# A change to a kernel

A Trainium2 kernel in raw Bass. Each change is traced through the code before it is run; then its result is given, and at the end why.

## The inputs

From the reference program:

~~~python
kernel_name = 'mk_xattn_ffn_d2_seqx_r4_a445f1'
~~~

The reference program's inputs, by name, type and shape:

~~~text
x: float32 [16, 128, 256]
ctx_1024: float32 [16, 128, 256]
mask_BxS2_if1: int32 [16, 128]
L0_xattn_igate_w: float32 [8, 768]
L0_xattn_igate_b: float32 [8]
L0_xattn_fgate_w: float32 [8, 768]
L0_xattn_fgate_b: float32 [8]
L0_xattn_ln_scale: float32 [256]
L0_ffn_w_gate: int32 [768, 256]
L0_ffn_w_up: int32 [768, 256]
L0_ffn_w_down: int32 [256, 768]
L1_xattn_W: float32 [256, 256]
L1_xattn_diagonal: float32 [256]
L1_ffn_w1_w: float32 [1024, 256]
L1_ffn_w1_s: float32 [1024]
L1_ffn_w2_w: float32 [1024, 256]
L1_ffn_w2_s: float32 [1024]
L1_ffn_h1_w: float32 [1024, 1024]
L1_ffn_h1_s: float32 [1024]
L1_ffn_h2_w: float32 [1024, 1024]
L1_ffn_h2_s: float32 [1024]
L1_ffn_w3_w: float32 [256, 1024]
L1_ffn_w3_s: float32 [256]
~~~

## The kernel

This version passes the check below. Parts that the changes do not touch are left out, as marked.

~~~python
from contextlib import ExitStack
import concourse.bass as bass
from concourse import mybir
from concourse.alu_op_type import AluOpType as ALU
ACT = mybir.ActivationFunctionType
F32 = mybir.dt.float32
F32R = mybir.dt.float32r
BF16 = mybir.dt.bfloat16
I32 = mybir.dt.int32
U16 = mybir.dt.uint16
AX = mybir.AxisListType
P = 128
NB, S, D = 16, 128, 256
NH, DH = 8, 32
KD = D // P
Q = 4
G = NB // Q
GT = Q * S
HB = 768
MB = HB // P
HD = 1024
MD = HD // P
VW = DH + 1
PVW = 3 * VW
UN = 2 * Q
RA = 3 + 3 * Q
MOVES = 16 * 6
MASKED = 1e30
BIG = 3e38
SCALE_B = 1.0 / 127.0
RS_DH = float(DH) ** -0.5
NEG = -10000.0
EXP_ONLY, EXP_AND_LN, SILU = 0, 6, 18
EPS = 1e-6
CONSTS = 16 * 10
NRAW = 2 * G
W_ALL = 2 * KD * HD + MD * D + 2 * MD * HD
# ... lines 38 to 41 left out
FLAG_BUFS = 4
FLAG_ITEMS = G * FLAG_BUFS
FLAG_W = W_ALL // FLAG_ITEMS
RING = 2
ITEMS_G = 3 * MD + 2
class Chain:
    def __init__(self, eng, sem, per, index):
        self.eng, self.sem, self.per, self.base, self.n = eng, sem, per, index * per, 0
    def step(self, ins):
        ins.then_inc(self.sem, 1)
        self.n += 1
    def settle(self):
        self.eng.wait_ge(self.sem, self.base + self.n)
    def settle_apart(self):
        self.settle()
        self.eng.sem_inc(self.sem, 1)
        self.n += 1
    def start_apart(self):
        self.eng.sem_inc(self.sem, 1)
        self.n += 1
    def end(self):
        assert self.n == self.per, (self.n, self.per)
def two_layers(nc, x_in, ctx_in, ctxT_in, mask_in, gw_in, gb_in, lns_in, l0gu_in, l0d_in, xaw_in, diag_in,
               w_all_in, s_cols_in, s3_in, ident_in, tri_in, ones_rows_in, out):
    es = ExitStack()
    base = [(nc.sbuf_base + 63) // 64 * 64]
    sizes = {F32: 4, F32R: 4, I32: 4, BF16: 2, U16: 2}
    def place(at, name, shape, dt):
        n = sizes[dt]
        for d in shape[1:]:
            n *= d
        t = nc.alloc_sbuf_tensor_at(name, shape, dt, offset=at[0])
        at[0] += (n + 31) // 32 * 32
        return t
    def sem(name):
        return es.enter_context(nc.semaphore(name))
    with es:
# ... lines 79 to 91 left out
        assert rawd_at[0] <= base[0]
        xT = place(base, "xT", [P, 2, 2, KD, GT], F32R)
        xn = place(base, "xn", [P, Q, D], F32)
        stage_at = [base[0]]
        stage = place(base, "stage", [P, 2, HD], F32)
        kstC = place([stage_at[0]], "kstC", [P, 2, KD, GT], F32)
        silD = place(stage_at, "silD", [P, 2, GT], F32)
        h32 = place(stage_at, "h32", [P, 2, GT], F32)
        xaw = place(base, "xaw", [P, 2, KD, D], F32R)
        idf = place(base, "idf", [P, P], F32)
        idb = place(base, "idb", [P, P], BF16)
        tri = place(base, "tri", [P, Q, S], BF16)
        lns = place(base, "lns", [P, D], F32)
        s3 = place(base, "s3", [P, D], F32)
        st6 = place(base, "st6", [P, Q, 6], F32)
        mv = place(base, "mv", [P, Q, 2], F32)
        ve = place(base, "ve", [P, Q], F32)
        rstd = place(base, "rstd", [P, Q], F32)
        mhalf = place(base, "mhalf", [P, Q], F32)
        h6 = place(base, "h6", [P, 6], F32)
        hmv = place(base, "hmv", [P, 2, 2], F32)
        hve = place(base, "hve", [P, 2], F32)
        hrs = place(base, "hrs", [P, 2], F32)
        hnm = place(base, "hnm", [P, 2], F32)
        hnb = place(base, "hnb", [P, 2], F32)
        mone = place(base, "mone", [P, 1], F32)
        scol = place(base, "scol", [P, 4, MD], F32)
        diag = place(base, "diag", [P, KD], F32)
        facc = place(base, "facc", [P, 2 * G + FLAG_ITEMS], F32)
        fsum = place(base, "fsum", [P, 2], F32)
        onec = place(base, "onec", [P, 1], F32)
# ... lines 123 to 134 left out
        V = place(r1, "V", [P, 2, Q, NH + 2, VW], F32)
# ... lines 136 to 158 left out
        a3 = [r2b[0]]
# ... lines 160 to 162 left out
        NR = NH * Q
        gi = place(a3, "gi", [NR, S], F32)
        gf = place(a3, "gf", [NR, S], F32)
        gb = place(a3, "gb", [NR, 2], F32)
        fab = place(a3, "fab", [NR, S], F32)
        fmn = place(a3, "fmn", [NR, S], F32)
        fl = place(a3, "fl", [NR, S], F32)
        one_r = place(a3, "one_r", [NR, S], F32)
        cs = place(a3, "cs", [NR, S], F32)
        Z = place(a3, "Z", [NR, 2, S], F32)
        zr = place(a3, "zr", [NR, 2, S], F32)
        zp = place(a3, "zp", [NR, 3, 2, S], BF16)
        Er = place(a3, "Er", [NR, S], F32)
        ET = place(a3, "ET", [P, 2, NR], F32)
        hm = place(a3, "hm", [P, 2, NH, DH], F32)
        graw = place(a3, "graw", [P, 3 * KD, 2 * NH], F32)
        gsum = place(a3, "gsum", [P, KD, 2 * NH], F32)
        assert a3[0] <= nc.sbuf_usable_end, a3[0]
        b3 = [r2b[0]]
        hB = place(b3, "hB", [P, 2, MB, GT], F32R)
        silB = place(b3, "silB", [P, 2, GT], F32)
        hfB = place(b3, "hfB", [P, 2, GT], F32)
        assert b3[0] <= nc.sbuf_usable_end, b3[0]
        ps = es.enter_context(nc.psum_tensor("ps", [P, 8, GT], F32))
        TR, EX, QK, PV = 0, 2, 4, 6
        GB, UB, OB = 2, 4, 6
        PJ, SCB, ATB = 2, 4, 5
# ... lines 190 to 204 left out
        def tr_bank(c):
            return ps[:, TR + c, :]
        def move_rows(sp, u):
            for part in range(3):
                sp.dma_start(Rr[part:part + 1, u, :, :, :, :], zp[:, part, 0, :]).then_inc(s["z_moved"], 16)
                sp.dma_start(Lr[3 + part * Q:3 + part * Q + Q, u, :, :, :], zp[:, part, 1, :])\
                    .then_inc(s["z_moved"], 16)
        block = es.enter_context(nc.Block())
        @block.sync
        def _(sp):
            sp.dma_start(x[:, 0:Q, :], x_in[0:Q].rearrange("b s d -> s b d")).then_inc(s["x_first"], 16)
            sp.dma_start(idf[:, :], ident_in).then_inc(s["ident_ld"], 16)
            sp.dma_start(kstA[:, :, :], ctxT_in[:, :, 0:GT]).then_inc(ctxT_ld[0], 16)
            sp.dma_start(graw[:, :, :], gw_in).then_inc(s["gw_ld"], 16)
            sp.dma_start(x[:, Q:2 * Q, :], x_in[Q:2 * Q].rearrange("b s d -> s b d")).then_inc(s["x_second"], 16)
# ... lines 220 to 228 left out
            sp.wait_ge(s["klo_done"], 1)
            sp.dma_start(kstA[:, :, :], ctxT_in[:, :, GT:2 * GT]).then_inc(ctxT_ld[1], 16)
            sp.wait_ge(s["const_set"], 3)
            def values(g, u):
                for q in range(Q):
                    sp.dma_start(V[:, u, q, 0:NH, 0:DH],
                                 ctx_in[Q * g + q].rearrange("t (h d) -> t h d", d=DH)).then_inc(v_ld[u], 16)
            def queries_in(g, u, q):
                if q == 0:
                    sp.wait_ge(s["xlo_done"], KD * (g + 1))
                    sp.wait_ge(s["xhi_done"], KD * (g + 1))
                sp.wait_ge(s["qk_done"], UN * g + 2 * q + 2)
                for j in range(Q):
                    sp.dma_start(Qb[DH * j:DH * j + DH, q % 2, :, :, j, :].bitcast(F32),
                                 xT[DH * j:DH * j + DH, u, :, :, q * S:(q + 1) * S].bitcast(F32))\
                        .then_inc(qb_ld[q % 2], 16)
            def gates_in(g):
                sp.wait_ge(s["gate_copied"], g + 1)
                sp.dma_start(gi[:, :], gsb[0:NH, :].rearrange("h (q t) -> h q t", q=Q)).then_inc(s["gate_moved"], 16)
                sp.dma_start(gf[:, :], gsb[NH:2 * NH, :].rearrange("h (q t) -> h q t", q=Q))\
                    .then_inc(s["gate_moved"], 16)
            def lead_in(g, u):
                values(g, u)
                queries_in(g, u, 0)
                sp.wait_ge(s["z_ready"], g + 1)
                move_rows(sp, u)
                queries_in(g, u, 1)
# ... lines 256 to 275 left out
                    if u == 0:
                        lead_in(gn, 1 - u)
                    else:
                        with sp.If(i < 1):
                            lead_in(gn, 1 - u)
            for u in range(2):
                sp.dma_start(kstC[:, u, :, :], ctxT_in[:, :, u * GT:(u + 1) * GT]).then_inc(ctxT_ld[u], 16)
            sp.wait_ge(s["flag_sums"], 1)
            sp.wait_ge(s["pv_done"], NB + 2)
            with sp.Fori(0, G) as g:
                for m in range(FLAG_BUFS):
                    sp.wait_ge(s["flag_used"], FLAG_BUFS * g + m + 1)
                    sp.dma_start(looked[:, m, :], w_all_in[:, bass.ds((FLAG_BUFS * g + m) * FLAG_W, FLAG_W)])\
                        .then_inc(flag_ld[m], 16)
            with sp.Fori(0, 2) as i:
                for u in range(2):
# ... lines 292 to 294 left out
                    for q in range(Q):
                        sp.dma_start(V[:, u, q, 0:NH, 0:DH],
                                     ctx_in[Q * g + q].rearrange("t (h d) -> t h d", d=DH))\
                            .then_inc(v_ld[u], 16)
# ... lines 299 to 311 left out
                    def block_in(dst, src):
                        nonlocal n
                        if n < RING:
                            sp.wait_ge(s["d_out"], Q * g + 1)
                        else:
                            sp.wait_ge(s["d_pre"], 3 * MD * g + n - RING + 1)
                        sp.dma_start(dst, src).then_inc(ring_ld[n % RING], 16)
                        n += 1
# ... lines 320 to 330 left out
        def _(pool):
            own = [0]
            def step(ins):
                ins.then_inc(s["pool_own"], 1)
                own[0] += 1
            def settle():
                pool.wait_ge(s["pool_own"], own[0])
            pool.sem_inc(s["xA_done"], 2)
            step(nc.gpsimd.memset(mhalf[:, :], -0.5))
            step(nc.gpsimd.memset(mone[:, :], -1.0))
            step(nc.gpsimd.memset(gw[:, :, :, :].bitcast(F32), 0.0))
            nc.gpsimd.memset(Qb[:, 0, :, :, :, :].bitcast(F32), 0.0).then_inc(s["const_set"], 1)
            pool.wait_ge(s["gw_ld"], 16)
            step(nc.gpsimd.tensor_tensor(gsum[:, :, :], graw[:, KD:2 * KD, :], graw[:, 2 * KD:3 * KD, :], ALU.add))
            settle()
            W = 2 * NH
            step(nc.gpsimd.tensor_copy(gw[:, 0, 0:KD, 0:W], graw[:, 0:KD, :]))
            step(nc.gpsimd.tensor_copy(gw[:, 0, KD:2 * KD, 0:W], gsum[:, :, :]))
            settle()
            nc.gpsimd.tensor_tensor(gw[:, 1, 0:KD, 0:W], graw[:, 0:KD, :], gw[:, 0, 0:KD, 0:W], ALU.subtract)\
# ... lines 351 to 353 left out
            def inv_root(n):
                pool.wait_ge(s["mv_ready"], n + 1)
                nc.gpsimd.tensor_tensor(rstd[:, :], ve[:, :], mhalf[:, :], ALU.pow).then_inc(s["rstd_ready"], 1)
            def k_lo(n, kst, u):
                pool.wait_ge(s["khi_done"], n + 1)
                nc.gpsimd.tensor_tensor(kT[:, u, 1, :, :], kst, kT[:, u, 0, :, :], ALU.subtract)\
                    .then_inc(s["klo_done"], 1)
# ... lines 361 to 365 left out
            def pieces(i, u):
                gu = (slice(None), bass.ds(i, 1), u)
                pool.dma_start(l0[:, 0, bass.ds(i, 1), u, :], l0gu_in[gu]).then_inc(s["hi_ld"], 16)
                pool.dma_start(rawgu[:, bass.ds(i, 1), u, :], l0gu_in[gu]).then_inc(s["hi_ld"], 16)
                if u == 0:
                    pool.dma_start(xaw[:, 0, bass.ds(i, 1), :], xaw_in[:, bass.ds(i, 1), :]).then_inc(s["hi_ld"], 16)
                    pool.dma_start(rawx[:, bass.ds(i, 1), :], xaw_in[:, bass.ds(i, 1), :]).then_inc(s["hi_ld"], 16)
                else:
                    m = bass.ds(i * (MB // 2), MB // 2)
                    pool.dma_start(l0d[:, 0, m, :], l0d_in[:, m, :]).then_inc(s["hi_ld"], 16)
                    pool.dma_start(rawd[:, bass.ds(i, 1), :, :].rearrange("p a m w -> p (a m) w"), l0d_in[:, m, :])\
                        .then_inc(s["hi_ld"], 16)
            pieces(0, 0)
            def lows(i, u):
                nc.gpsimd.tensor_tensor(l0[:, 1, bass.ds(i, 1), u, :], rawgu[:, bass.ds(i, 1), u, :],
                                        l0[:, 0, bass.ds(i, 1), u, :], ALU.subtract).then_inc(s["l0_lo"], 1)
                if u == 0:
                    nc.gpsimd.tensor_tensor(xaw[:, 1, bass.ds(i, 1), :], rawx[:, bass.ds(i, 1), :],
                                            xaw[:, 0, bass.ds(i, 1), :], ALU.subtract).then_inc(s["l0_lo"], 1)
                else:
                    m = bass.ds(i * (MB // 2), MB // 2)
                    nc.gpsimd.tensor_tensor(l0d[:, 1, m, :], rawd[:, bass.ds(i, 1), :, :],
                                            l0d[:, 0, m, :], ALU.subtract).then_inc(s["l0_lo"], 1)
            def h_root(b, par):
                pool.wait_ge(s["hstat_ready"], b + 1)
                c = slice(par, par + 1)
                nc.gpsimd.tensor_tensor(hnm[:, c], hmv[:, par, 0:1], mone[:, :], ALU.mult).then_inc(s["root_own"], 1)
                nc.gpsimd.tensor_tensor(hrs[:, c], hve[:, c], mhalf[:, 0:1], ALU.pow).then_inc(s["root_own"], 1)
                pool.wait_ge(s["root_own"], 2 * b + 2)
                nc.gpsimd.tensor_tensor(hnb[:, c], hnm[:, c], hrs[:, c], ALU.mult).then_inc(s["hrs_ready"], 1)
            def h_add(b, par):
                h = hm[:, par, :, :].rearrange("p h d -> p (h d)")
                pool.wait_ge(s["hn_done"], b + 1)
                nc.gpsimd.tensor_tensor(h, h, lns[:, :], ALU.mult).then_inc(s["scaled"], 1)
                pool.wait_ge(s["scaled"], b + 1)
                pool.sem_inc(s["pool_x"], 1)
                nc.gpsimd.tensor_tensor(x[:, b, :], x[:, b, :], h, ALU.add).then_inc(s["xA_done"], 1)
            with pool.Fori(0, 2) as i:
                for u in range(2):
                    g = 2 * i + u
                    gn = g + 1 if u == 0 else G // 2
                    b0 = Q * g
                    if u == 0:
                        with pool.If(i > 0):
                            h_root(2 * Q - 1, 1)
                            k_lo(G - 1, kstA[:, :, :], 1)
                            h_add(2 * Q - 2, 0)
                    else:
                        h_root(b0 - 1, 1)
                        with pool.If(i < 1):
                            k_lo(2, kstA[:, :, :], 0)
                        h_add(b0 - 2, 0)
                    h_root(b0, 0)
                    if u == 0:
                        inv_root(g + 2)
                        with pool.If(i > 0):
                            h_add(2 * Q - 1, 1)
                    else:
                        with pool.If(i < 1):
                            inv_root(3)
                        h_add(b0 - 1, 1)
                    pool.wait_ge(s["hi_ld"], 64 * (g + 1))
                    lows(i, u)
                    h_root(b0 + 1, 1)
                    h_add(b0, 0)
                    if u == 0:
                        pieces(i, 1)
                    else:
                        with pool.If(i < 1):
                            pieces(1, 0)
                    h_root(b0 + 2, 0)
                    h_add(b0 + 1, 1)
            h_root(NB - 1, 1)
            h_add(NB - 2, 0)
            h_add(NB - 1, 1)
            inv_root(G + 1)
            pool.wait_ge(s["xA_done"], NB + 2)
            for u in range(2):
                k_lo(G + u, kstC[:, u, :, :], u)
            for k in range(MD):
                pool.dma_start(h1[:, k, :], w_all_in[:, SEC_H1 + k * HD:SEC_H1 + (k + 1) * HD])\
                    .then_inc(s["h1_ld"], 16)
            with pool.Fori(0, G) as g:
                inv_root(g + G + 2)
            pool.wait_ge(s["flag_sums"], 2)
            pool.dma_start(w1[:, :, :], w_all_in[:, SEC_W1:SEC_W2].rearrange("p (k f) -> p k f", k=KD))\
                .then_inc(s["w_ld"], 16)
            pool.dma_start(w2[:, :, :], w_all_in[:, SEC_W2:SEC_W3].rearrange("p (k f) -> p k f", k=KD))\
                .then_inc(s["w_ld"], 16)
            pool.dma_start(w3[:, :, :], w_all_in[:, SEC_W3:SEC_H1].rearrange("p (k f) -> p k f", k=MD))\
                .then_inc(s["w_ld"], 16)
# ... lines 457 to 471 left out
            with pool.Fori(0, 2) as i:
                for u in range(2):
# ... lines 474 to 480 left out
                    for q in range(Q):
                        pool.wait_ge(s["xD_done"], 2 + Q * g + q + 1)
                        pool.dma_start(out[Q * g + q], x[:, Q * g + q, :]).then_inc(s["out_done"], 16)
            pool.wait_ge(s["out_done"], 16 * NB)
        @block.tensor
        def _(pe):
# ... lines 487 to 491 left out
            def turn_x(n, first=False):
                pe.wait_ge(s["xn_ready"], n + 1)
                if not first:
                    pe.wait_ge(s["xlo_done"], KD * n)
                for c in range(KD):
                    for q in range(Q):
                        last = nc.tensor.transpose(ps[:, TR + c, q * S:(q + 1) * S], xn[:, q, c * P:(c + 1) * P],
                                                   idf[:, :])
                last.then_inc(s["tr_done"], 1)
            def three(o, lhs, rhs, first, last, weight_moves=False):
                mm(o, lhs(0), rhs(0), start=first, stop=False)
                mm(o, lhs(0), rhs(1), start=False, stop=False)
                return mm(o, lhs(1), rhs(0), start=False, stop=last)
            def two(o, lhs, rhs, first, last, weight_moves=False):
                mm(o, lhs(0), rhs(0), start=first, stop=False)
                if weight_moves:
                    return mm(o, lhs(1), rhs(0), start=False, stop=last)
                return mm(o, lhs(0), rhs(1), start=False, stop=last)
            def gates(g, u):
                pe.wait_ge(s["klo_done"], g + 1)
                pe.wait_ge(s["xlo_done"], KD * (g + 1))
                for c in range(2 * KD):
                    src = (lambda p, c=c: xT[:, u, p, c, :]) if c < KD else (lambda p, c=c: kT[:, u, p, c - KD, :])
                    last = three(tr_bank(0), lambda p, c=c: gw[:, p, c, :], src, c == 0, c == 2 * KD - 1)
                last.then_inc(s["gate_done"], 1)
            def turn_e(g):
                pe.wait_ge(s["er_ready"], g + 1)
                pe.sem_inc(s["pe_own"], 1)
                nc.tensor.transpose(ps[:, TR + 1, 0:NR], Er[:, :], idf[0:NR, 0:NR]).then_inc(s["er_turned"], 1)
            def expo(g, u, k):
                q, quad = k // 2, k % 2
                n = UN * g + k
                if k == 0:
                    pe.wait_ge(s["z_moved"], MOVES * (g + 1))
                pe.wait_ge(s["d_ready"], n + 1)
                mm(ps[:, EX + quad, :], Lr[:, u, quad, q, :], Rr[:, u, :, quad, q, :],
                   start=True, stop=False)
                mm(ps[:, EX + quad, :], idb[:, :], tri[:, :, :], start=False, stop=True)\
                    .then_inc(s["expo_done"], 1)
            def qk(g, u, k):
                q, quad = k // 2, k % 2
                n = UN * g + k
                if quad == 0:
                    pe.wait_ge(qb_ld[q % 2], 64 * (2 * g + q // 2 + 1))
                pe.wait_ge(s["c_ready"], n + 1)
                three(ps[:, QK + quad, :], lambda p: kT[:, u, p, quad, q * S:(q + 1) * S],
                      lambda p: Qb[:, q % 2, p, quad, :, :], True, True).then_inc(s["qk_done"], 1)
            def pv(b, par, nth, q):
                if q == 0:
                    pe.wait_ge(v_ld[par], 16 * Q * nth)
                pe.wait_ge(s["pv_used"], b + 1)
                for quad in range(2):
                    pe.wait_ge(s["c_ready"], 2 * b + quad + 3)
                    for j in range(Q):
                        h = Q * quad + j
                        last = mm(ps[:, PV + quad, j * PVW:(j + 1) * PVW], Cts[q % 2][:, quad, j, :],
                                  V[:, par, q, h:h + 3, :], start=True, stop=True)
                last.then_inc(s["pv_done"], 1)
# ... lines 550 to 579 left out
                    def ahead():
                        pe.wait_ge(s["gate_copied"], gn + 1)
                        pe.wait_ge(s["et_ready"], gn + 1)
                        turn_x(g + 2 if u == 0 else 3)
# ... lines 584 to 590 left out
            pv(NB - 1, 1, 2, Q - 1)
            pe.wait_ge(s["pv_used"], NB + 1)
            pe.wait_ge(s["l0_lo"], NRAW)
            pe.wait_ge(s["flag_ready"], 1)
# ... lines 595 to 612 left out
                        def down(q, ks):
                            for k in ks:
                                if q == 0:
                                    pe.wait_ge(s["hlo_ready"], MB * g + k + 3)
                                last = by(ps[:, OB + q % 2, 0:D], lambda p: hB[:, p, k, q * S:(q + 1) * S],
                                          lambda p: l0d[:, p, k, :], k == 0, k == MB - 1, weight_moves=True)
                            if k == MB - 1:
                                last.then_inc(s["down_done"], 1)
# ... lines 621 to 631 left out
            with pe.Else():
                stage_b(False)
            pe.wait_ge(s["xB_done"], NB + 2)
            def keys(g, u):
                pe.wait_ge(s["klo_done"], G + g + 1)
                for m in range(KD):
                    pe.wait_ge(s["qrc_done"], KD * g + m + 1)
                    for c in range(KD):
                        last = three(ps[:, PJ + m, :], lambda p: xaw[:, p, c, m * P:(m + 1) * P],
                                     lambda p: kT[:, u, p, c, :], c == 0, c == KD - 1)
                    last.then_inc(s["kr_done"], 1)
            def queries(g, u):
                pe.wait_ge(s["xlo_done"], KD * (2 * G + g + 1))
                for m in range(KD):
                    pe.wait_ge(s["krc_done"], KD * g + m + 1)
                    for c in range(KD):
                        last = three(ps[:, PJ + m, :], lambda p: xaw[:, p, c, m * P:(m + 1) * P],
                                     lambda p: xT[:, u, p, c, :], c == 0, c == KD - 1)
                    last.then_inc(s["qr_done"], 1)
# ... lines 651 to 655 left out
            with pe.Fori(0, 2) as i:
                for u in range(2):
# ... lines 658 to 678 left out
                    for q in range(Q):
                        mm(ps[:, OB + q // 2, (q % 2) * D:(q % 2 + 1) * D].rearrange("p (h d) -> p h d", d=DH),
                           alT[:, q, :], V[:, u, q, 0:NH, 0:DH], start=True, stop=True).then_inc(s["av_done"], 1)
            pe.wait_ge(s["xC_done"], NB + 2)
            pe.wait_ge(s["w_ld"], 48)
            pe.wait_ge(s["h1_ld"], 16 * MD)
            pe.wait_ge(s["h2_ld"], 16 * MD)
            def wide(o, lhs, rhs, k, n_k, general):
                for p in range(2):
                    a, b = lhs(k, p), rhs(k, p)
                    if general:
                        a, b = a.bitcast(F32), b.bitcast(F32)
                    last = mm(o, a, b, start=(k == 0 and p == 0), stop=(k == n_k - 1 and p == 1))
                return last
# ... lines 693 to 699 left out
                        def block_wait():
                            if general:
                                pe.wait_ge(ring_ld[item % RING], 16 * ((ITEMS_G // RING) * g + item // RING + 1))
                        def block_free(last, name):
                            nonlocal item
                            last.then_inc(s[name], 1)
                            item += 1
# ... lines 707 to 767 left out
        def _(act):
# ... lines 769 to 773 left out
            def x_hi(n, par):
                for c in range(KD):
                    act.wait_ge(s["tr_done"], n + 1)
                    fn(xT[:, par, 0, c, :], tr_bank(c), ACT.Copy).then_inc(s["xhi_done"], 1)
            def k_hi(nth, kst, par):
                act.wait_ge(ctxT_ld[par], 16 * nth)
                fn(kT[:, par, 0, :, :], kst, ACT.Copy).then_inc(s["khi_done"], 1)
            def gate_copy(g):
                act.wait_ge(s["gate_done"], g + 1)
                fn(gsb[:, :], ps[0:2 * NH, TR, :], ACT.Copy).then_inc(s["gate_copied"], 1)
            def log_part(g):
                act.wait_ge(s["ab_ready"], g + 1)
                fn(fl[:, :], fab[:, :], ACT.Exp, scale=-1.0).then_inc(s["act_own"], 1)
                act.wait_ge(s["act_own"], g + 1)
                fn(fl[:, :], fl[:, :], ACT.Ln, bias=1.0).then_inc(s["ln_ready"], 1)
            def floor_part(g):
                act.wait_ge(s["ncs_ready"], g + 1)
                fn(Er[:, :], Er[:, :], ACT.Exp).then_inc(s["er_ready"], 1)
            def low_sum(view, to, name):
                low = view.bitcast(U16).rearrange("p (w a) -> p w a", a=2)[:, :, 0:1]
                fn(view.rearrange("p (w a) -> p w a", a=1), low, ACT.Copy, accum_out=to).then_inc(s[name], 1)
            def table_set(n):
                nc.scalar.add_instruction(mybir.InstLoadActFuncSet(name=nc.get_next_instruction_name(),
                                                                   engine=mybir.EngineType.Activation,
                                                                   act_func_set_id=n))
            def h_scale(b, par):
                h = hm[:, par, :, :].rearrange("p h d -> p (h d)")
                act.wait_ge(s["hrs_ready"], b + 1)
                fn(h, h, ACT.Identity, bias=hnb[:, par:par + 1], scale=hrs[:, par:par + 1]).then_inc(s["hn_done"], 1)
            table_set(EXP_AND_LN)
            k_hi(1, kstA[:, :, :], 0)
# ... lines 805 to 810 left out
            with act.Fori(0, 2) as i:
                for u in range(2):
# ... lines 813 to 815 left out
                    for k in range(UN):
# ... lines 817 to 820 left out
                        fn(Dt[:, quad, :, :], ps[:, EX + quad, :].rearrange("p (j t) -> p j t", j=Q), ACT.Exp,
                           scale=-1.0).then_inc(s["d_ready"], 1)
                        if k == 0:
                            if u == 0:
                                with act.If(i > 0):
                                    k_hi(2, kstA[:, :, :], 1)
                                    h_scale(2 * Q - 2, 0)
                            else:
                                h_scale(Q * g - 2, 0)
                                more(lambda: k_hi(2, kstA[:, :, :], 0))
                        if k == 2:
                            if u == 0:
                                with act.If(i > 0):
                                    h_scale(2 * Q - 1, 1)
                            else:
                                h_scale(Q * g - 1, 1)
                        if k in (4, 6):
                            h_scale(Q * g + k // 2 - 2, k // 2 % 2)
                        if k == 1:
                            more(lambda: gate_copy(gn))
                        if k == 3:
                            more(lambda: log_part(gn))
                        if k == 4:
                            more(lambda: floor_part(gn))
# ... lines 845 to 851 left out
                            if u == 0:
                                x_hi(g + 2, u)
                            else:
                                more(lambda: x_hi(3, u))
            act.wait_ge(s["raw_seen"], G + G // 2)
            fn(facc[:, 0:2 * G], facc[:, 0:2 * G], ACT.Copy, accum_out=fsum[:, 0:1]).then_inc(s["flag_sums"], 1)
            h_scale(NB - 2, 0)
            act.wait_ge(s["qk_done"], UN * G + 4)
            for u in range(2):
                k_hi(3, kstC[:, u, :, :], u)
            h_scale(NB - 1, 1)
            table_set(SILU)
            act.wait_ge(s["xA_done"], NB + 2)
            def look(g, m):
                act.wait_ge(flag_ld[m], 16 * (g + 1))
                low_sum(looked[:, m, :], facc[:, bass.ds(FLAG_BUFS * g + m + 2 * G, 1)], "flag_used")
            with act.Fori(0, 2) as i:
                for u in range(2):
                    g = 2 * i + u
# ... lines 871 to 882 left out
                            look(g, m // 2)
                    x_hi(G + g + 1, 1 - u)
                    look(g, 2)
                    look(g, 3)
            act.wait_ge(s["flag_used"], FLAG_ITEMS + FLAG_BUFS)
            fn(facc[:, 2 * G:], facc[:, 2 * G:], ACT.Copy, accum_out=fsum[:, 1:2]).then_inc(s["flag_sums"], 1)
            def relu_keys(g):
                for m in range(KD):
                    act.wait_ge(s["kr_done"], KD * g + m + 1)
                    fn(kr[:, m, :], ps[:, PJ + m, :], ACT.Relu).then_inc(s["krc_done"], 1)
            table_set(EXP_ONLY)
            act.wait_ge(s["down_done"], NB)
            relu_keys(0)
            with act.Fori(0, 2) as i:
# ... lines 897 to 908 left out
            table_set(SILU)
            act.wait_ge(s["av_done"], NB + 2 * Q)
            with act.Fori(0, 2) as i:
                for u in range(2):
# ... lines 913 to 938 left out
        def _(dve):
# ... lines 940 to 952 left out
            dve.sem_inc(s["d_lo"], 2)
            def x_stats(n, b0):
                ch = Chain(dve, s["dve_prep"], 2 * Q + 1, n)
                for q in range(Q):
                    ch.step(v.bn_stats(st6[:, q, :], x[:, b0 + q, :]))
                ch.settle_apart()
                for q in range(Q):
                    ch.step(v.bn_aggr(mv[:, q, :], st6[:, q, :]))
                ch.settle()
                ch.end()
                v.tensor_scalar(ve[:, :], mv[:, :, 1], 1e-5, None, ALU.add).then_inc(s["mv_ready"], 1)
            def x_norm(n, b0):
                dve.wait_ge(s["rstd_ready"], n + 1)
                for q in range(Q):
                    last = v.tensor_scalar(xn[:, q, :], x[:, b0 + q, :], mv[:, q, 0:1], rstd[:, q:q + 1],
                                           ALU.subtract, ALU.mult)
                last.then_inc(s["xn_ready"], 1)
            def x_lo(n, par):
                for c in range(KD):
                    dve.wait_ge(s["xhi_done"], KD * n + c + 1)
                    v.tensor_tensor(xT[:, par, 1, c, :], tr_bank(c), xT[:, par, 0, c, :], ALU.subtract)\
                        .then_inc(s["xlo_done"], 1)
            A2 = 9
            def gate_a(g):
                dve.wait_ge(s["gate_moved"], 32 * (g + 1))
                ch = Chain(dve, s["dve_a2"], A2, g)
                ch.step(v.tensor_scalar(fmn[:, :], gf[:, :], gb[:, 1:2], None, ALU.add))
                ch.settle()
                v.scalar_tensor_tensor(out=fab[:, :], in0=fmn[:, :], scalar=-1.0, in1=fmn[:, :], op0=ALU.mult,
                                       op1=ALU.max).then_inc(s["ab_ready"], 1)
                return ch
            def gate_b(g, ch):
                dve.wait_ge(s["ln_ready"], g + 1)
                ch.settle()
                ch.step(v.scalar_tensor_tensor(out=fl[:, :], in0=fmn[:, :], scalar=0.0, in1=fl[:, :],
                                               op0=ALU.min, op1=ALU.subtract))
                ch.settle()
                ch.step(v.tensor_tensor_scan(cs[:, :], one_r[:, :], fl[:, :], 0.0, ALU.mult, ALU.add))
                ch.settle()
                ch.step(v.scalar_tensor_tensor(out=Z[:, 1, :], in0=gi[:, :], scalar=gb[:, 0:1], in1=cs[:, :],
                                               op0=ALU.add, op1=ALU.subtract))
                ch.settle()
                ch.step(v.tensor_scalar(Z[:, 1, :], Z[:, 1, :], -1.0, None, ALU.mult))
                ch.settle()
                ch.step(v.tensor_tensor_scan(Z[:, 0, :], Z[:, 1, :], Z[:, 1, :], BIG, ALU.min, ALU.min))
                ch.settle()
                v.tensor_tensor(Er[:, :], Z[:, 0, :], cs[:, :], ALU.subtract).then_inc(s["ncs_ready"], 1)
            def gate_c(g, ch):
                ch.step(v.tensor_copy(zp[:, 0, :, :], Z[:, :, :]))
                ch.settle()
                ch.step(v.tensor_tensor(zr[:, :, :], Z[:, :, :], zp[:, 0, :, :], ALU.subtract))
                ch.settle()
                ch.step(v.tensor_copy(zp[:, 1, :, :], zr[:, :, :]))
                ch.settle()
                v.tensor_tensor(zp[:, 2, :, :], zr[:, :, :], zp[:, 1, :, :], ALU.subtract).then_inc(s["z_ready"], 1)
                ch.end()
            def floor_copy(g, par):
                dve.wait_ge(s["er_turned"], g + 1)
                v.tensor_scalar(ET[:, par, :], ps[:, TR + 1, 0:NR], EPS, None, ALU.add).then_inc(s["et_ready"], 1)
            def weigh(g, k):
                n, q, quad = UN * g + k, k // 2, k % 2
                dve.wait_ge(s["d_ready"], n + 3)
                dve.wait_ge(s["qk_done"], n + 5)
                dve.wait_ge(s["pv_done"], Q * g + q + 1)
                v.scalar_tensor_tensor(out=Cts[q % 2][:, quad, :, :].rearrange("p j t -> p (j t)"),
                                       in0=ps[:, QK + quad, :], scalar=RS_DH,
                                       in1=Dt[:, quad, :, :].rearrange("p j t -> p (j t)"),
                                       op0=ALU.mult, op1=ALU.mult).then_inc(s["c_ready"], 1)
            def finish(b, par, q):
                ch = Chain(dve, s["dve_unit"], 7, b)
                pvb = ps[:, PV:PV + 2, 0:Q * PVW].rearrange("p a (j w) -> p a j w", j=Q)
                floor = ET[:, par, :].rearrange("p (j a q) -> p a j q", a=2, q=Q)[:, :, :, q]
                flat = hm[:, q % 2, :, :].rearrange("p h d -> p (h d)")
                dve.wait_ge(s["pv_done"], b + 3)
                ch.step(v.tensor_scalar(den[:, 0, :, :], pvb[:, :, :, DH], -1.0, EPS, ALU.mult, ALU.add))
                ch.step(v.scalar_tensor_tensor(out=den[:, 1, :, :], in0=pvb[:, :, :, DH], scalar=EPS, in1=floor,
                                               op0=ALU.add, op1=ALU.max))
                ch.settle()
                ch.step(v.tensor_tensor(den[:, 1, :, :], den[:, 0, :, :], den[:, 1, :, :], ALU.max))
                ch.settle()
                ch.step(v.reciprocal(den[:, 2, :, :], den[:, 1, :, :]))
                ch.settle()
                dve.wait_ge(s["xA_done"], b + 1)
                v.tensor_tensor(hm[:, q % 2, :, :].rearrange("p (a j) d -> p a j d", a=2), pvb[:, :, :, 0:DH],
                                den[:, 2, :, :].rearrange("p a (j o) -> p a j o", o=1).to_broadcast([P, 2, Q, DH]),
                                ALU.mult).then_inc(s["pv_used"], 1)
                dve.wait_ge(s["pv_used"], b + 2)
                ch.step(v.bn_stats(h6[:, :], flat))
                ch.settle_apart()
                ch.step(v.bn_aggr(hmv[:, q % 2, :], h6[:, :]))
                ch.settle()
                v.tensor_scalar(hve[:, q % 2:q % 2 + 1], hmv[:, q % 2, 1:2], 1e-5, None, ALU.add)\
                    .then_inc(s["hstat_ready"], 1)
                ch.end()
            v.memset(one_r[:, :], 1.0)
            v.memset(onec[:, :], 1.0)
            v.memset(facc[:, :], 0.0)
            v.memset(Qb[:, 1, :, :, :, :].bitcast(F32), 0.0).then_inc(s["const_set"], 1)
# ... lines 1051 to 1067 left out
            with dve.Fori(0, 2) as i:
                for u in range(2):
# ... lines 1070 to 1075 left out
                    for q in range(Q):
# ... lines 1077 to 1080 left out
                            def close():
                                finish(last, 1 - u, Q - 1)
                            before(close)
                        if q == 1:
                            more(lambda: state.update(ch=gate_a(gn)))
                            finish(b - 1, u, q - 1)
                            more(lambda: gate_b(gn, state["ch"]))
                            if u == 0:
                                dve.wait_ge(s["xA_done"], 2 * g + 2)
                                x_stats(g + 2, 8 - 8 * i)
                            else:
                                more(lambda: x_stats(3, 3 * Q))
                        if q == 2:
                            more(lambda: gate_c(gn, state["ch"]))
                            finish(b - 1, u, q - 1)
# ... lines 1096 to 1103 left out
                                x_lo(g + 2, u)
                            else:
                                more(lambda: x_lo(3, u))
            dve.wait_ge(s["flag_tot"], 1)
            v.tensor_scalar(fint[:, 0:1], ps[0:1, EX, 0:1], 0.0, None, ALU.is_gt).then_inc(s["flag_ready"], 1)
            finish(NB - 1, 1, Q - 1)
            dve.wait_ge(s["xA_done"], NB + 2)
            with dve.Fori(0, 2) as i:
                for u in range(2):
                    g = 2 * i + u
                    gn = g + 1 if u == 0 else G // 2
                    b1 = Q * (g + 1) if u == 0 else 8 - 8 * i
                    dve.wait_ge(s["xB_done"], Q * g + 2)
# ... lines 1117 to 1132 left out
                    for q in range(Q):
                        dve.wait_ge(s["down_done"], Q * g + q + 1)
                        b = Q * g + q
                        v.scalar_tensor_tensor(out=x[:, b, :], in0=ps[:, OB + q % 2, 0:D], scalar=SCALE_B,
                                               in1=x[:, b, :], op0=ALU.mult, op1=ALU.add).then_inc(s["xB_done"], 1)
            dve.wait_ge(s["xB_done"], NB + 2)
            x_stats(2 * G + 1, Q)
            x_norm(2 * G + 1, Q)
            def scale_queries(g):
                for m in range(KD):
                    dve.wait_ge(s["qr_done"], KD * g + m + 1)
                    v.tensor_scalar(qr[:, m, :], ps[:, PJ + m, :], 0.0, diag[:, m:m + 1], ALU.max, ALU.mult)\
                        .then_inc(s["qrc_done"], 1)
            dve.wait_ge(s["flag_tot"], 2)
            v.tensor_scalar(fint[:, 1:2], ps[0:1, OB, 0:1], 0.0, None, ALU.is_gt).then_inc(s["flag_ready"], 1)
            scale_queries(0)
            with dve.Fori(0, 2) as i:
                for u in range(2):
# ... lines 1151 to 1153 left out
                    dve.wait_ge(s["mask_ld"], 16 * (g + 1))
                    v.tensor_scalar(mf[:, :, :], mk[:, :, :], -NEG, NEG, ALU.mult, ALU.add).then_inc(s["mask_free"], 1)
                    dve.wait_ge(s["sc_done"], g + 1)
                    dve.wait_ge(s["mask_free"], g + 2)
# ... lines 1158 to 1162 left out
                    ch.settle()
                    v.tensor_scalar(nmx[:, :], smx[:, :], -1.0, None, ALU.mult).then_inc(s["sm_ready"], 1)
                    x_lo(2 * G + g + 1, 1 - u)
                    if u == 0:
# ... lines 1167 to 1180 left out
                    for q in range(Q):
# ... lines 1182 to 1184 left out
                        v.scalar_tensor_tensor(out=x[:, b, :], in0=ps[:, OB + q // 2, (q % 2) * D:(q % 2 + 1) * D],
                                               scalar=rrs[:, q:q + 1],
                                               in1=x[:, b, :], op0=ALU.mult, op1=ALU.add).then_inc(s["xC_done"], 1)
            dve.wait_ge(s["av_done"], NB + 2 * Q)
            dve.wait_ge(s["xC_done"], NB + 2)
            with dve.Fori(0, 2) as i:
                for u in range(2):
# ... lines 1192 to 1223 left out
                    for q in range(Q):
# ... lines 1225 to 1229 left out
                        dve.wait_ge(s["ot_ready"], b + 1)
                        v.tensor_tensor(x[:, b, :], x[:, b, :], ot[:, q % 2, :], ALU.add).then_inc(s["xD_done"], 1)
def if_later(eng, i, f):
    with eng.If(i > 0):
        f()
def if_more(eng, i, f):
    with eng.If(i < 1):
        f()
def kernel(x, ctx_1024, mask_BxS2_if1, L0_xattn_igate_w, L0_xattn_igate_b, L0_xattn_fgate_w, L0_xattn_fgate_b,
# ... lines 1239 to 1244 left out
    def rows(w):
        t = np.asarray(w).T
        return np.ascontiguousarray(t.reshape(t.shape[0] // P, P, t.shape[1]).transpose(1, 0, 2))
    def cols(v):
        return np.asarray(v).reshape(-1, P).T
# ... lines 1250 to 1288 left out
    args = {k: nc.dram_tensor(k, a.shape, mybir.dt.from_np(a.dtype), kind="ExternalInput").ap()
            for k, a in arrays.items()}
    args["out"] = nc.dram_tensor("out", (NB, S, D), F32, kind="ExternalOutput").ap()
# ... lines 1292 to 1295 left out
~~~

## The check

Each version is built for the chip and then run in the instruction-level simulator with its race detector on. The run must end, and the outputs must be finite and agree with the reference within bounds. A version can fail by a data race, a semaphore race, a deadlock, NaN or inf, wrong values, a read of memory that it has not written, or a refusal by the build. The simulator fills memory that was never written with NaN and refuses most reads of bytes that still belong to an earlier tile. The race detector takes semaphore waits and drains, with what follows from them, as order. Queue order serves between TensorE's matmuls and transposes, except in the row-tile case below; on another engine it does not order a compute instruction's write after an earlier compute instruction's read, whatever the distance. It also counts as data races, when nothing orders them, two engines on one PSUM bank and 32-partition quadrant, reads included; two matmuls from different row tiles of one tiling mode into one bank and quadrant; and two Pool instructions in which different Q7 cores both read or both write the same 16 partitions, the cores being counted from each operand's start partition. A wait on an engine's compute instruction covers its earlier compute instructions. Most reads of SBUF or PSUM bytes last written under another tensor's name are refused, padding included.

## Change 1, to the kernel above

~~~diff
--- before.py
+++ after.py
@@ -95,6 +95,7 @@
         stage_at = [base[0]]
         stage = place(base, "stage", [P, 2, HD], F32)
         kstC = place([stage_at[0]], "kstC", [P, 2, KD, GT], F32)
+        hm = place([stage_at[0] + KD * GT * 4], "hm", [P, Q, NH, DH], F32)
         silD = place(stage_at, "silD", [P, 2, GT], F32)
         h32 = place(stage_at, "h32", [P, 2, GT], F32)
         xaw = place(base, "xaw", [P, 2, KD, D], F32R)
@@ -109,11 +110,11 @@
         rstd = place(base, "rstd", [P, Q], F32)
         mhalf = place(base, "mhalf", [P, Q], F32)
         h6 = place(base, "h6", [P, 6], F32)
-        hmv = place(base, "hmv", [P, 2, 2], F32)
-        hve = place(base, "hve", [P, 2], F32)
-        hrs = place(base, "hrs", [P, 2], F32)
-        hnm = place(base, "hnm", [P, 2], F32)
-        hnb = place(base, "hnb", [P, 2], F32)
+        hmv = place(base, "hmv", [P, Q, 2], F32)
+        hve = place(base, "hve", [P, Q], F32)
+        hrs = place(base, "hrs", [P, Q], F32)
+        hnm = place(base, "hnm", [P, Q], F32)
+        hnb = place(base, "hnb", [P, Q], F32)
         mone = place(base, "mone", [P, 1], F32)
         scol = place(base, "scol", [P, 4, MD], F32)
         diag = place(base, "diag", [P, KD], F32)
@@ -174,7 +175,6 @@
         zp = place(a3, "zp", [NR, 3, 2, S], BF16)
         Er = place(a3, "Er", [NR, S], F32)
         ET = place(a3, "ET", [P, 2, NR], F32)
-        hm = place(a3, "hm", [P, 2, NH, DH], F32)
         graw = place(a3, "graw", [P, 3 * KD, 2 * NH], F32)
         gsum = place(a3, "gsum", [P, KD, 2 * NH], F32)
         assert a3[0] <= nc.sbuf_usable_end, a3[0]
@@ -279,6 +279,8 @@
                         with sp.If(i < 1):
                             lead_in(gn, 1 - u)
             for u in range(2):
+                if u == 1:
+                    sp.wait_ge(s["xA_done"], NB + 4)
                 sp.dma_start(kstC[:, u, :, :], ctxT_in[:, :, u * GT:(u + 1) * GT]).then_inc(ctxT_ld[u], 16)
             sp.wait_ge(s["flag_sums"], 1)
             sp.wait_ge(s["pv_done"], NB + 2)
@@ -335,7 +337,7 @@
                 own[0] += 1
             def settle():
                 pool.wait_ge(s["pool_own"], own[0])
-            pool.sem_inc(s["xA_done"], 2)
+            pool.sem_inc(s["xA_done"], 4)
             step(nc.gpsimd.memset(mhalf[:, :], -0.5))
             step(nc.gpsimd.memset(mone[:, :], -1.0))
             step(nc.gpsimd.memset(gw[:, :, :, :].bitcast(F32), 0.0))
@@ -407,46 +409,46 @@
                     b0 = Q * g
                     if u == 0:
                         with pool.If(i > 0):
-                            h_root(2 * Q - 1, 1)
                             k_lo(G - 1, kstA[:, :, :], 1)
-                            h_add(2 * Q - 2, 0)
+                            h_root(2 * Q - 1, 3)
+                            h_add(2 * Q - 2, 2)
                     else:
-                        h_root(b0 - 1, 1)
                         with pool.If(i < 1):
                             k_lo(2, kstA[:, :, :], 0)
-                        h_add(b0 - 2, 0)
+                        h_root(b0 - 1, 3)
+                        h_add(b0 - 2, 2)
                     h_root(b0, 0)
                     if u == 0:
                         inv_root(g + 2)
                         with pool.If(i > 0):
-                            h_add(2 * Q - 1, 1)
+                            h_add(2 * Q - 1, 3)
                     else:
                         with pool.If(i < 1):
                             inv_root(3)
-                        h_add(b0 - 1, 1)
+                        h_add(b0 - 1, 3)
+                    h_root(b0 + 1, 1)
                     pool.wait_ge(s["hi_ld"], 64 * (g + 1))
                     lows(i, u)
-                    h_root(b0 + 1, 1)
                     h_add(b0, 0)
+                    h_root(b0 + 2, 2)
                     if u == 0:
                         pieces(i, 1)
                     else:
                         with pool.If(i < 1):
                             pieces(1, 0)
-                    h_root(b0 + 2, 0)
                     h_add(b0 + 1, 1)
-            h_root(NB - 1, 1)
-            h_add(NB - 2, 0)
-            h_add(NB - 1, 1)
+            h_root(NB - 1, 3)
+            h_add(NB - 2, 2)
+            h_add(NB - 1, 3)
             inv_root(G + 1)
-            pool.wait_ge(s["xA_done"], NB + 2)
-            for u in range(2):
-                k_lo(G + u, kstC[:, u, :, :], u)
+            pool.wait_ge(s["xA_done"], NB + 4)
+            k_lo(G, kstC[:, 0, :, :], 0)
             for k in range(MD):
                 pool.dma_start(h1[:, k, :], w_all_in[:, SEC_H1 + k * HD:SEC_H1 + (k + 1) * HD])\
                     .then_inc(s["h1_ld"], 16)
             with pool.Fori(0, G) as g:
                 inv_root(g + G + 2)
+            k_lo(G + 1, kstC[:, 1, :, :], 1)
             pool.wait_ge(s["flag_sums"], 2)
             pool.dma_start(w1[:, :, :], w_all_in[:, SEC_W1:SEC_W2].rearrange("p (k f) -> p k f", k=KD))\
                 .then_inc(s["w_ld"], 16)
@@ -824,18 +826,18 @@
                             if u == 0:
                                 with act.If(i > 0):
                                     k_hi(2, kstA[:, :, :], 1)
-                                    h_scale(2 * Q - 2, 0)
+                                    h_scale(2 * Q - 2, 2)
                             else:
-                                h_scale(Q * g - 2, 0)
+                                h_scale(Q * g - 2, 2)
                                 more(lambda: k_hi(2, kstA[:, :, :], 0))
                         if k == 2:
                             if u == 0:
                                 with act.If(i > 0):
-                                    h_scale(2 * Q - 1, 1)
+                                    h_scale(2 * Q - 1, 3)
                             else:
-                                h_scale(Q * g - 1, 1)
+                                h_scale(Q * g - 1, 3)
                         if k in (4, 6):
-                            h_scale(Q * g + k // 2 - 2, k // 2 % 2)
+                            h_scale(Q * g + k // 2 - 2, k // 2 - 2)
                         if k == 1:
                             more(lambda: gate_copy(gn))
                         if k == 3:
@@ -855,13 +857,12 @@
                                 more(lambda: x_hi(3, u))
             act.wait_ge(s["raw_seen"], G + G // 2)
             fn(facc[:, 0:2 * G], facc[:, 0:2 * G], ACT.Copy, accum_out=fsum[:, 0:1]).then_inc(s["flag_sums"], 1)
-            h_scale(NB - 2, 0)
+            h_scale(NB - 2, 2)
             act.wait_ge(s["qk_done"], UN * G + 4)
-            for u in range(2):
-                k_hi(3, kstC[:, u, :, :], u)
-            h_scale(NB - 1, 1)
+            k_hi(3, kstC[:, 0, :, :], 0)
+            h_scale(NB - 1, 3)
             table_set(SILU)
-            act.wait_ge(s["xA_done"], NB + 2)
+            act.wait_ge(s["xA_done"], NB + 4)
             def look(g, m):
                 act.wait_ge(flag_ld[m], 16 * (g + 1))
                 low_sum(looked[:, m, :], facc[:, bass.ds(FLAG_BUFS * g + m + 2 * G, 1)], "flag_used")
@@ -886,6 +887,7 @@
                     look(g, 3)
             act.wait_ge(s["flag_used"], FLAG_ITEMS + FLAG_BUFS)
             fn(facc[:, 2 * G:], facc[:, 2 * G:], ACT.Copy, accum_out=fsum[:, 1:2]).then_inc(s["flag_sums"], 1)
+            k_hi(3, kstC[:, 1, :, :], 1)
             def relu_keys(g):
                 for m in range(KD):
                     act.wait_ge(s["kr_done"], KD * g + m + 1)
@@ -1022,7 +1024,7 @@
                 ch = Chain(dve, s["dve_unit"], 7, b)
                 pvb = ps[:, PV:PV + 2, 0:Q * PVW].rearrange("p a (j w) -> p a j w", j=Q)
                 floor = ET[:, par, :].rearrange("p (j a q) -> p a j q", a=2, q=Q)[:, :, :, q]
-                flat = hm[:, q % 2, :, :].rearrange("p h d -> p (h d)")
+                flat = hm[:, q, :, :].rearrange("p h d -> p (h d)")
                 dve.wait_ge(s["pv_done"], b + 3)
                 ch.step(v.tensor_scalar(den[:, 0, :, :], pvb[:, :, :, DH], -1.0, EPS, ALU.mult, ALU.add))
                 ch.step(v.scalar_tensor_tensor(out=den[:, 1, :, :], in0=pvb[:, :, :, DH], scalar=EPS, in1=floor,
@@ -1033,15 +1035,15 @@
                 ch.step(v.reciprocal(den[:, 2, :, :], den[:, 1, :, :]))
                 ch.settle()
                 dve.wait_ge(s["xA_done"], b + 1)
-                v.tensor_tensor(hm[:, q % 2, :, :].rearrange("p (a j) d -> p a j d", a=2), pvb[:, :, :, 0:DH],
+                v.tensor_tensor(hm[:, q, :, :].rearrange("p (a j) d -> p a j d", a=2), pvb[:, :, :, 0:DH],
                                 den[:, 2, :, :].rearrange("p a (j o) -> p a j o", o=1).to_broadcast([P, 2, Q, DH]),
                                 ALU.mult).then_inc(s["pv_used"], 1)
                 dve.wait_ge(s["pv_used"], b + 2)
                 ch.step(v.bn_stats(h6[:, :], flat))
                 ch.settle_apart()
-                ch.step(v.bn_aggr(hmv[:, q % 2, :], h6[:, :]))
-                ch.settle()
-                v.tensor_scalar(hve[:, q % 2:q % 2 + 1], hmv[:, q % 2, 1:2], 1e-5, None, ALU.add)\
+                ch.step(v.bn_aggr(hmv[:, q, :], h6[:, :]))
+                ch.settle()
+                v.tensor_scalar(hve[:, q:q + 1], hmv[:, q, 1:2], 1e-5, None, ALU.add)\
                     .then_inc(s["hstat_ready"], 1)
                 ch.end()
             v.memset(one_r[:, :], 1.0)
@@ -1086,7 +1088,7 @@
                             finish(b - 1, u, q - 1)
                             more(lambda: gate_b(gn, state["ch"]))
                             if u == 0:
-                                dve.wait_ge(s["xA_done"], 2 * g + 2)
+                                dve.wait_ge(s["xA_done"], 2 * g + 4)
                                 x_stats(g + 2, 8 - 8 * i)
                             else:
                                 more(lambda: x_stats(3, 3 * Q))
@@ -1107,7 +1109,7 @@
             dve.wait_ge(s["flag_tot"], 1)
             v.tensor_scalar(fint[:, 0:1], ps[0:1, EX, 0:1], 0.0, None, ALU.is_gt).then_inc(s["flag_ready"], 1)
             finish(NB - 1, 1, Q - 1)
-            dve.wait_ge(s["xA_done"], NB + 2)
+            dve.wait_ge(s["xA_done"], NB + 4)
             with dve.Fori(0, 2) as i:
                 for u in range(2):
                     g = 2 * i + u
~~~

### Trace

1. The hunks in order.
- `hm` becomes `[P, Q, NH, DH]`, placed at `stage_at[0] + KD*GT*4`.
- `hmv`, `hve`, `hrs`, `hnm`, `hnb` go from two slots to four.
- The old `hm` leaves `a3`, so `graw` and `gsum` move down.
- SP waits `xA_done >= NB+4` before loading `kstC[:, 1]`.
- Pool seeds `xA_done` with 4 instead of 2.
- In the Pool loop, `k_lo` goes before `h_root`, `h_root(b0+1)` before the `hi_ld` wait, `h_root(b0+2)` before `pieces`; the slots become 0 to 3.
- In the Pool tail, `k_lo(G+1)` moves behind the `inv_root` loop.
- On ACT, the `h_scale` slots change, `k_hi` for `kstC[:, 1]` moves behind the second `flag_sums`, and the wait becomes NB+4.
- On DVE, `finish` indexes by `q`, and the waits become `2*g+4` and NB+4.

2. Bytes. `stage` takes 2*1024*4 = 8192 B and `kstC` takes 2*2*512*4 = 8192 B, with half 0 at 0..4095 and half 1 at 4096..8191. `hm` takes 4*8*32*4 = 4096 B at 4096..8191, which is exactly `kstC[:, 1]`, `stage[:, 1]` and `h32`. It ends where `stage` ends, so `xaw` is not touched. `hmv` at 32 B and the others at 16 B still round to 32, so `base` does not grow. `a3` shrinks.

3. Does the seed fit four slots? `finish(b)` waits `xA_done >= b+1` before writing `hm[:, q]`. The last user of that slot is block b-4, and its `h_add` brings the count to 4+(b-4)+1 = b+1. For b=0..3 the seed 4 serves. For b=7 the count 8 means `h_add(3)`, and for b=15 the count 16 means `h_add(11)`. `h_add` comes after `h_scale` through `hn_done`, and `h_scale` after `h_root` through `hrs_ready`, so the old reads of `hm`, `hmv` and `hve` are covered.

4. Slot indices on Pool.
- At g=0: roots 0,1 in slots 0,1, add 0, root 2 in slot 2, add 1.
- At g=1: root 3 (3), add 2 (2), root 4 (0), add 3 (3), root 5 (1), add 4, root 6 (2), add 5.
- At i=1, u=0: 2Q-1 = 7 in slot 3 and 6 in slot 2.
- The tail has 15 in slot 3 and 14 in slot 2.

ACT at k=4 and k=6 uses block Q*g+0 and Q*g+1 with slots `k//2-2` = 0 and 1. Its k=0 and k=2 uses have slots 2 and 3. DVE uses `q`. All agree, and every block's increments keep their order.

5. Can Pool overwrite `hnm`, `hrs` or `hnb` too early? `h_root(b)` stands after `h_add(b-4)` in every trip, and that call waited `hn_done >= b-3`, which covers ACT's reads and Pool's own `hnb` operation. DVE's own last read of `hmv[:, q]`, writing `hve`, carries `hstat_ready`; the chain through Pool to `xA_done` orders it before the rewrite. `h6` and `den` have one buffer set as before: `settle` orders `h6`, and `pv_used >= b+2` orders the `den` read. Neither needs the looser `xA_done`.

6. The other threshold: `x_stats(g+2, 8-8*i)` waits `2*g+4`. At g=0 it reads raw blocks 8..11 and the seed satisfies the wait. At g=2 it reads blocks 0..3 and waits 8 = 4+4, so `h_add(3)` is complete.

7. Does `k_lo` ahead of `h_root` close a cycle? At g=1, `k_lo(2)` waits `khi_done >= 3`. ACT runs `h_scale(2, 2)` first, which needs `h_root(2)`, issued at the end of g=0. Next comes `k_hi`, and `h_scale(3)` only at k=2. At g=2, ACT runs `k_hi` before `h_scale(6)`; `h_root(6)` was issued in g=1. The delayed `h_root(3)` and `h_add(2)` serve only `h_scale(3)` and `finish(6)`, both later. No cycle appears.

8. The later `pieces`: `h_root(b0+2)` waits `hstat_ready >= b0+3`, from `finish(b0+2)` at q=3 of the same group. That finish needs `xA_done >= b0+3`, count 4+(b0-1), hence `h_add(b0-2)`, which was issued earlier in the same trip. The pieces are first needed for `hi_ld >= 64*(g+1)` in the next group. The earlier `h_root(b0+1)` needs `finish(b0+1)`, which does not depend on `lows`. `l0_lo` is awaited in the printed code only after stage A.

9. Tail, first half. SP issues `kstC[:, 0]` before its new wait, so ACT's `k_hi(3, kstC[:, 0], 0)`, which waits `ctxT_ld[0] >= 48`, can proceed to `h_scale(NB-1, 3)`. Pool then does `h_add(15)` and reaches 4+16 = 20 = NB+4. SP's wait closes and nothing in that chain needs SP. The count 20 also orders DVE's stats, ACT's scaling and Pool's adds on `hm` before the DMA overwrites those bytes. The Trainium skill's DMA page says that only the full completion count means the data has landed; ACT waits `16 * 3` on `ctxT_ld[1]`.

10. Tail, second half. ACT does `k_hi` for `kstC[:, 1]` after `flag_sums`, bringing `khi_done` to 6. Pool's `k_lo(5)` follows `inv_root` for n=6..9. The last of these waits `x_stats(2G+1)`, which DVE reaches after stage B without `klo_done` 6. Only then does Pool wait `flag_sums >= 2`, and that increment precedes ACT's `k_hi`. ACT's `look` needs SP's flag loads, issued after step 9's wait closes. `keys(1)` waits `klo_done >= 6`, so no wrong half is read. ACT still passed `qk_done >= UN*G+4`, so PE's stage A reads of `kT[:, 1]` are finished.

11. Are `kstC[:, 1]` bytes reused before the late read? The printed uses of `silD`, `h32` and `stage` are placements only. Stage D comes after stage C, whose `keys(1)` depends on `k_lo(5)`. The deciding lines of stage_d and SP's ring are left out. `hm` is written by `finish` before any read under its own name, and `kstC[:, 1]` by DMA under its own.

12. Operands: `[P, 1]` scalars from `hnb` and `hrs` stay fp32 in SBUF, and Pool touches no PSUM. Copy under the SILU table is allowed: the Trainium skill's ScalarE page says that copy is in every set.

13. Weighing: all printed thresholds moved by two consistently, no cycle was found, and slot reuse is ordered. The riskiest access is the DMA into `kstC[:, 1]` over `hm`, closed by `sp.wait_ge(s["xA_done"], NB + 4)`. What remains is an unseen wait on `xA_done` or an unseen use of `stage`. The forecast is a pass.

Verdict before the run: it passes the check (chance of passing: 85 in 100).

### Result

The version passed the check.

## Why change 1 passed

A near version deadlocked:

~~~text
DeadlockException: Deadlock detected!
simulate(): machine quiescent with 25 timeline(s) still parked — deadlock:
  core 0 I-2160: parked on SemWait { wait: SyncWait { sync_type: semaphore, id: 147, ant_name: Some("silu_ready"), wait_mode: sem_ge_reg, wait_value: None, wait_reg: Some("PE_tmp_2157") }, receive_overhead_ns: 29 }
  core 0 I-336: parked on SemWait { wait: SyncWait { sync_type: semaphore, id: 152, ant_name: Some("xA_done"), wait_mode: sem_ge_imm, wait_value: Some(20), wait_reg: None }, receive_overhead_ns: 0 }
[cut]
~~~

From that version to this one:

~~~diff
--- before.py
+++ after.py
@@ -443,6 +443,5 @@
             inv_root(G + 1)
             pool.wait_ge(s["xA_done"], NB + 4)
-            for u in range(2):
-                k_lo(G + u, kstC[:, u, :, :], u)
+            k_lo(G, kstC[:, 0, :, :], 0)
             for k in range(MD):
                 pool.dma_start(h1[:, k, :], w_all_in[:, SEC_H1 + k * HD:SEC_H1 + (k + 1) * HD])\
@@ -450,4 +449,5 @@
             with pool.Fori(0, G) as g:
                 inv_root(g + G + 2)
+            k_lo(G + 1, kstC[:, 1, :, :], 1)
             pool.wait_ge(s["flag_sums"], 2)
             pool.dma_start(w1[:, :, :], w_all_in[:, SEC_W1:SEC_W2].rearrange("p (k f) -> p k f", k=KD))\
@@ -860,6 +860,5 @@
             h_scale(NB - 2, 2)
             act.wait_ge(s["qk_done"], UN * G + 4)
-            for u in range(2):
-                k_hi(3, kstC[:, u, :, :], u)
+            k_hi(3, kstC[:, 0, :, :], 0)
             h_scale(NB - 1, 3)
             table_set(SILU)
@@ -889,4 +888,5 @@
             act.wait_ge(s["flag_used"], FLAG_ITEMS + FLAG_BUFS)
             fn(facc[:, 2 * G:], facc[:, 2 * G:], ACT.Copy, accum_out=fsum[:, 1:2]).then_inc(s["flag_sums"], 1)
+            k_hi(3, kstC[:, 1, :, :], 1)
             def relu_keys(g):
                 for m in range(KD):
~~~

The easiest place to break is the end of stage A. `hm` now covers exactly the bytes of `kstC[:, 1]`, so SP holds that load behind `sp.wait_ge(s["xA_done"], NB + 4)`, a count of 20. The seed of 4 plus sixteen `h_add` calls gives 20, so block 15 must be added first, and that needs ACT's `h_scale(NB - 1, 3)`.

In the near version ACT ran `k_hi` for both halves before that `h_scale`. The second `k_hi` waited for the load, the load for `xA_done` 20, and 20 for the `h_scale` queued behind. The message shows `xA_done` parked at 20; it does not name the engine of I-336, and the PE wait on `silu_ready` is likely downstream.

The passing version runs only `k_hi(3, kstC[:, 0], 0)` there, whose load precedes SP's wait. Half 1 follows the second `flag_sums`.

Pool must move with it. `k_lo(G + 1, ...)` waits `khi_done` 6, which now comes after stage B, and stage B needs the `inv_root(g + G + 2)` loop. So it stands behind that loop; left in front, it would likely block too (not run). The deciding rule, that each engine issues its waits in program order, is read from the code; the message agrees.

On a chip. No chip run of this version is shown, and a pass in the simulator leaves that open.

The trace in hindsight. The forecast was right. Steps 9 and 10 decided it: half 0 loads before SP's wait, block 15 brings 4 + 16 = 20, and the half 1 `k_hi` and `k_lo` come after what they depend on. Step 7 is false in "serve only `h_scale(3)` and `finish(6)`": at g=2, `x_stats(g + 2, 8 - 8 * i)` waits `xA_done` 8, which also counts `h_add(2)`. That use is later as well, so no cycle follows. Step 13 is false in "all printed thresholds moved by two consistently": the wait in `finish`, `dve.wait_ge(s["xA_done"], b + 1)`, is unchanged, and with the seed of 4 it now asks for two adds fewer, which is what four slots allow, as step 3 worked out. Step 8's placing of `finish(b0+2)` at q=3 rested on left-out lines, and step 11 on unseen stage_d and ring lines. The pass settles for the simulator the doubts in step 13 about an unseen `xA_done` wait or `stage` use.

To carry over. When a buffer is laid over a later load's destination and that load gets a wait for the buffer's last use, check that no engine queues a consumer of the load ahead of its own step towards that last use. When the consumer moves later, check what stands behind its partner on the other engine.
